# A change to a kernel

A Trainium2 kernel in raw Bass. Each change is traced through the code before it is run; then its result is given, and at the end why.

## The inputs

From the reference program:

~~~python
kernel_name = 'mk_gps_d1_gnn_r16_01db31'
~~~

The reference program's inputs, by name, type and shape:

~~~text
x: float32 [3125, 256]
src: int32 [53125]
dst: int32 [53125]
edge_weight: float32 [53125]
L0_gnn_W: float32 [256, 256]
L0_gnn_b: float32 [256]
L0_mix_Wq: float32 [256, 256]
L0_mix_Wk: float32 [256, 256]
L0_mix_Wv: float32 [256, 256]
L0_mix_Wm: float32 [256, 256]
L0_mix_W1: float32 [512, 512]
L0_mix_W2: float32 [512, 256]
L0_mix_g1: float32 [256]
L0_mix_b1: float32 [256]
L0_mix_g2: float32 [256]
L0_mix_b2: float32 [256]
L0_ffn_gate_w: float32 [256, 16]
L0_ffn_gate_b: float32 [16]
L0_ffn_w1: float32 [16, 256, 512]
L0_ffn_w2: float32 [16, 256, 512]
L0_ffn_w3: float32 [16, 512, 256]
~~~

## The kernel

This version passes the check below. Parts that the changes do not touch are left out, as marked.

~~~python
import math
from contextlib import ExitStack
import concourse.bass as bass
from concourse import mybir
ALU = mybir.AluOpType
ACT = mybir.ActivationFunctionType
F32 = mybir.dt.float32
BF16 = mybir.dt.bfloat16
I32 = mybir.dt.int32
AX = mybir.AxisListType.X
DVE = (mybir.EngineType.DVE,)
PE = (mybir.EngineType.PE,)
# ... lines 13 to 18 left out
def gps_layer(nc, x, src, dst, edge_weight, gnn_W, gnn_b, Wq, Wk, Wv, Wm, W1, W2, g1, b1, g2, b2,
# ... lines 20 to 26 left out
    NG = 13
    COLS = -(-E // P)
    GE = COLS // NG
    GT = GE
    LAST_ROW = E - (P - 1) * COLS
    BINS = NT
    CROSS = BINS - 1
    STEPS = GT + CROSS
    FIELDS = 7
    LOW = 64
    CH = 8
    CHUNKS = GE // CH
    GC = 4
    EVEN = P - 16
    ROUND = LAST // 16 * 16
# ... lines 42 to 48 stand in the diff
    UNITS = GT // 2 + PAIRS
    HID = W1.shape[1]
# ... lines 51 to 53 left out
    EHC = EH // P
# ... lines 55 to 58 left out
    assert NG == (NT + 1) // 2 and NT == U * TURNS and GE * NG == COLS and 0 < LAST_ROW <= COLS and ETILES % WS == 0
    assert N <= LOW * LOW
    assert NT % YS == 1 and NT // YS == 6 and 2 * KC * HID == 2 * YS * C and GE % CH == 0 and GT % GC == 0 and CROSS % 2 == 0 and CROSS <= 32 and GT % BATCH == 0 and CROSS % BATCH == 0
# ... lines 62 to 64 left out
    with ExitStack() as ctx:
        def sb(name, shape, dt=F32):
            return ctx.enter_context(nc.sbuf_tensor(name, shape, dt))
        def sem(name):
            return ctx.enter_context(nc.semaphore(name))
# ... lines 70 to 77 left out
        before = sb("before", [P, P])
        after = sb("after", [P, P])
# ... lines 80 to 114 left out
        assert CROSS == 3 * BATCH and 5 * COLS <= CROSS * P
# ... lines 116 to 119 left out
        pieces = sb("pieces", [P, COLS // 2, FIELDS, 2], BF16)
        piece = [pieces[:, :, f, :] for f in range(FIELDS)]
# ... lines 122 to 143 left out
        ends = sb("ends", [BINS, 1])
# ... lines 145 to 147 left out
        tile_no = sb("tile_no", [GT, 1])
        listT = sb("listT", [GT, P])
        met_first = sb("met_first", [GT, CROSS])
# ... lines 151 to 153 left out
        parts = sb("parts", [P, 3, GT])
# ... lines 155 to 204 left out
        psum = ctx.enter_context(nc.psum_tensor("psum", [P, 8 * 512], F32))
        bank = [psum[:, i * 512:(i + 1) * 512] for i in range(8)]
        cross_before, ends_col, ends_row, bins_of_tiles, in_order = (
            bank[7][:, 0:BINS], bank[7][0:BINS, 32:33], bank[7][0:GT, 40:40 + BINS], bank[7][:, 72:72 + GT],
            bank[7][:, 104:104 + FIELDS * GT])
        turned_list, picked_list = bank[7][0:GT, 352:352 + P], bank[7][:, 480:480 + CROSS]
        edges_padded, edges_loaded, weights_loaded, first_weights, zero_pad = sem("edges_padded"), sem("edges_loaded"), sem("weights_loaded"), sem("first_weights"), sem("zero_pad")
        gnn_loaded, late_weights = sem("gnn_loaded"), sem("late_weights")
        consts_ready, var_ready, std_ready, xn_ready, y_stored = sem("consts_ready"), sem("var_ready"), sem("std_ready"), sem("xn_ready"), [sem(f"y_stored{h}") for h in range(2)]
        x_loaded = [sem(f"x_loaded{i}") for i in range(TURNS)]
        gnn_turned, gnnT_ready = sem("gnn_turned"), sem("gnnT_ready")
        xn_turned, xnT_kept, y_made, y_kept, k_made, k_exp, k_ready = (
            sem("xn_turned"), sem("xnT_kept"), sem("y_made"), sem("y_kept"), sem("k_made"), sem("k_exp"), sem("k_ready"))
        xk_added, keys_summed, xk_ready, kv_made, kvd_ready = sem("xk_added"), sem("keys_summed"), sem("xk_ready"), sem("kv_made"), sem("kvd_ready")
        base_ready, biases_loaded = sem("base_ready"), sem("biases_loaded")
        counts_ready, prefix_ready, record_ready, reordered, list_ready = sem("counts_ready"), sem("prefix_ready"), sem("record_ready"), sem("reordered"), sem("list_ready")
        hot_ready, met, evicted, rows_named = sem("hot_ready"), sem("met"), sem("evicted"), sem("rows_named")
        scaled = sem("scaled")
        cross_hot_ready, d_root = sem("cross_hot_ready"), sem("d_root")
        list_kept, list_turned, listT_kept, list_picked, picks_kept = (
            sem("list_kept"), sem("list_turned"), sem("listT_kept"), sem("list_picked"), sem("picks_kept"))
        gathered = [[sem(f"gathered{h}_{q}") for q in range(GT // GC)] for h in range(2)]
        slot_hot_ready = sem("slot_hot_ready")
        d_q, d_exp, d_elu, d_att, d_msg = sem("d_q"), sem("d_exp"), sem("d_elu"), sem("d_att"), sem("d_msg")
        d_msgT, d_msgT_kept, d_merged, d_n1 = sem("d_msgT"), sem("d_msgT_kept"), sem("d_merged"), sem("d_n1")
        d_n1T, d_n1T_kept, d_hidden, d_relu, d_down, d_down_read = (
            sem("d_n1T"), sem("d_n1T_kept"), sem("d_hidden"), sem("d_relu"), sem("d_down"), sem("d_down_read"))
        d_var, d_std = [sem(f"d_var{n}") for n in range(2)], [sem(f"d_std{n}") for n in range(2)]
        n3_ready, n3_stored, n3_turned, n3T_kept, gated, gate_made, gate_kept = sem("n3_ready"), sem("n3_stored"), sem("n3_turned"), sem("n3T_kept"), sem("gated"), sem("gate_made"), sem("gate_kept")
        logits_neg, exp_ready, choice_counts, choice_prefix, slots_ready = sem("logits_neg"), sem("exp_ready"), sem("choice_counts"), sem("choice_prefix"), sem("slots_ready")
        etiles_made, row_numbers, tile_numbers = sem("etiles_made"), sem("row_numbers"), sem("tile_numbers")
        places_made, tokens_summed, tokens_ready = sem("places_made"), sem("tokens_summed"), sem("tokens_ready")
        e_weights = [sem(f"e_weights{s}") for s in range(WS)]
        e_rows = [sem(f"e_rows{s}") for s in range(WS)]
        e_turned, e_feat, e_h1, e_h2, e_silu, e_hidden, e_out, e_out_sb = (
            sem("e_turned"), sem("e_feat"), sem("e_h1"), sem("e_h2"), sem("e_silu"), sem("e_hidden"), sem("e_out"), sem("e_out_sb"))
        e_saved = [sem(f"e_saved{s}") for s in range(WS)]
        chosen_back, out_ready, out_written = [sem(f"chosen_back{i}") for i in range(TURNS)], sem("out_ready"), sem("out_written")
        def pair_of(i):
            return list(range(2 * i, min(2 * i + 2, NT)))
# ... lines 245 to 258 left out
        def _(sp):
# ... lines 260 to 313 left out
            up, down = ((e_w1, ew1, KC), (e_w2, ew2, KC)), ((e_w3, ew3, EHC),)
# ... lines 315 to 352 left out
        def _(act):
            act.sem_inc(e_silu, 2)
            act.wait_ge(consts_ready, 1)
            def x_roots(i):
                own = slice(i % TURNS * U, (i % TURNS + 1) * U)
                act.wait_ge(var_ready, i + 1)
                act.activation(x_root[:, 0, own], x_stat[:, own, 7], ACT.Sqrt, bias=epsc[:, 0:1]).then_inc(std_ready, 1)
            def cross_hot(g, b):
                act.wait_ge(picks_kept, g + 1)
                if g >= 1:
                    act.wait_ge(met, (g - 1) * STEPS + GT + (b + 1) * BATCH)
                its = slice(b * BATCH, (b + 1) * BATCH)
                for j in range(BATCH):
                    act.activation(cross_hots[:, b * BATCH + j, :], iota[:, :], ACT.Abs, bias=picked[g % 2][:, b * BATCH + j:b * BATCH + j + 1])
                act.drain()
                act.activation(cross_hots[:, its, :], cross_hots[:, its, :], ACT.Relu, scale=-1.0, bias=1.0).then_inc(cross_hot_ready, 1)
            def first_scaled(i):
# ... lines 370 to 373 left out
                last.then_inc(d_n1, 1)
            def keep_list(g):
                act.wait_ge(list_turned, g + 1)
                act.activation(listT[:, :], turned_list, ACT.Copy).then_inc(listT_kept, 1)
# ... lines 378 to 395 left out
            def exp_keys(t):
# ... lines 397 to 401 left out
                act.activation(k_neg[:, t % KC, :], k_neg[:, t % KC, :], ACT.Exp, scale=-1.0).then_inc(k_exp, 1)
# ... lines 403 to 415 left out
            act.preload_act_table(ACT.Exp)
            for t in range(NT):
                exp_keys(t)
                if t == 13:
                    keep_list(0)
            def query_exp(i):
                act.wait_ge(d_q, i + 1)
                w = KC * len(pair_of(i)) * P
                act.activation(q_neg[:, 0:w], bank[5][:, 0:w], ACT.Relu, scale=-1.0)
                act.drain()
                act.activation(q_neg[:, 0:w], q_neg[:, 0:w], ACT.Exp, scale=-1.0).then_inc(d_exp, 1)
            def message_turned(i):
                act.wait_ge(d_msgT, i + 1)
                w = len(pair_of(i)) * P
                act.activation(feat[:, :, 0:w], bank[4][:, 0:KC * w].rearrange("p (k c) -> p k c", k=KC), ACT.Copy).then_inc(d_msgT_kept, 1)
            def std(n, i):
                act.wait_ge(d_var[n], i + 1)
                w = len(pair_of(i))
                act.activation(stat[:, n, 0:w, 8], stat[:, n, 0:w, 7], ACT.Sqrt, bias=epsc[:, 0:1]).then_inc(d_std[n], 1)
            def n1_turned(i):
                act.wait_ge(d_n1T, i + 1)
                w = len(pair_of(i)) * P
# ... lines 438 to 441 left out
            def hidden_relu(i, half):
                act.wait_ge(d_hidden, 2 * i + half + 1)
                w = len(pair_of(i)) * P
                act.activation(relu_h[:, 2 * half:2 * half + 2, 0:w], bank[5 + half][:, 0:2 * w].rearrange("p (m c) -> p m c", m=2),
                               ACT.Relu).then_inc(d_relu, 1)
            def scale_rows(g, q):
                h = g % 2
                act.wait_ge(gathered[h][q], 16 * GC * (g // 2 + 1))
                for t in range(q * GC, (q + 1) * GC):
                    last = act.activation(rows[h][:, t, :], rows[h][:, t, :], ACT.Copy, scale=weight[h][:, t:t + 1])
                last.then_inc(scaled, 1)
            scale_rows(0, 0)
            act.wait_ge(xk_added, NT)
            act.activation(XK[:, :, :], bank[5][:, :].rearrange("p (k c) -> p k c", k=KC), ACT.Copy).then_inc(xk_ready, 1)
            scale_rows(0, 1)
            query_exp(0)
            act.preload_act_table(ACT.Sqrt)
            act.wait_ge(weights_loaded, 16 * 8)
            for g in range(NG):
                more = g + 1 < NG
                if g == 0:
                    scale_rows(0, 2)
                    keep_list(1)
                    scale_rows(0, 3)
                    message_turned(0)
                    scale_rows(0, 4)
                    std(0, 0)
                    first_scaled(0)
                    scale_rows(0, 5)
# ... lines 471 to 505 stand in the diff
                    act.wait_ge(gate_made, t // 4 - 1)
                act.activation(n3T[:, t % 8, :], bank[t % 4][:, 0:C], ACT.Copy).then_inc(n3T_kept, 1)
# ... lines 508 to 524 left out
            act.preload_act_table(ACT.Exp)
            act.wait_ge(logits_neg, 1)
            act.activation(logits[:, :, :], logits[:, :, :], ACT.Exp).then_inc(exp_ready, 1)
# ... lines 528 to 530 left out
            act.preload_act_table(ACT.Silu)
# ... lines 532 to 539 left out
        def _(pool):
# ... lines 541 to 563 left out
            pool.iota(tile_no[:, :], [[0, 1]], base=0, channel_multiplier=1, allow_small_or_imprecise_dtypes=True)
# ... lines 565 to 586 left out
            def gather(g):
                h = g % 2
                pool.wait_ge(list_ready, g + 1)
# ... lines 590 to 593 left out
                for t in range(GT):
                    if g == 0:
                        pool.wait_ge(xk_added, min(9 + t // 2, NT))
                    if g >= 1 and (g - 1) * STEPS + STEPS * t // GT > 0:
                        pool.wait_ge(met, (g - 1) * STEPS + STEPS * t // GT)
# ... lines 599 to 602 left out
            for g in range(NG):
# ... lines 604 to 621 left out
        def _(pe):
            for s in (e_turned, e_h1, e_h2, e_out):
                pe.sem_inc(s, 2)
# ... lines 625 to 631 stand in the diff
                pe.matmul(ends_row, ones[:, 0:GT], count_end, start=True, stop=True)
                pe.matmul(ends_col, count_end, ones[:, 0:1], start=True, stop=True).then_inc(prefix_ready, 1)
            def reorder(g, k):
                pe.wait_ge(record_ready, g * CHUNKS + k + 1)
                pe.wait_ge(slot_hot_ready, g * CHUNKS + k + 1)
                if k == 0:
                    pe.matmul(bins_of_tiles, ones[0:BINS, :], meets[:, :], start=True, stop=True)
                for c in range(CH):
                    last = pe.matmul(in_order, in_slot[k % 2][:, c // 2, :, c % 2], record[k % 2][:, c // 2, :, :, c % 2].rearrange("p f t -> p (f t)"),
                                     start=(k == 0 and c == 0), stop=(k == CHUNKS - 1 and c == CH - 1))
                last.then_inc(reordered, 1)
            def turn_list(g):
                pe.wait_ge(list_kept, g + 1)
                pe.transpose(turned_list, node[g % 2], ident[:, :]).then_inc(list_turned, 1)
            def pick_list(g):
                pe.wait_ge(listT_kept, g + 1)
                pe.wait_ge(list_ready, g + 1)
                pe.matmul(picked_list, listT[:, :], met_first[:, :], start=True, stop=True)\
                    .then_inc(list_picked, 1)
# ... lines 651 to 689 left out
            prefix(0)
            pe.wait_ge(first_weights, 32)
            pe.wait_ge(y_kept, NT)
            for t in range(NT + 3):
# ... lines 694 to 697 left out
                if t in (4, 6, 8, 10):
                    reorder(0, (t - 4) // 2)
                if t == 13:
                    turn_list(0)
                if t == 15:
                    pick_list(0)
                if t == 17:
                    prefix(1)
                if t in (22, 23, 25, 27):
                    reorder(1, (22, 23, 25, 27).index(t))
# ... lines 708 to 716 left out
            def query(i):
                w = len(pair_of(i)) * P
                if i >= 1:
                    pe.wait_ge(d_relu, 2 * i - 1)
                for m in range(KC):
                    for k in range(KC):
                        last = pe.matmul(bank[5][:, m * w:(m + 1) * w], wq[:, k, m * P:(m + 1) * P], xnT[:, k, 2 * i * P:2 * i * P + w],
                                         start=(k == 0), stop=(k == KC - 1))
                last.then_inc(d_q, 1)
            def attend(i):
                w = len(pair_of(i)) * P
# ... lines 728 to 732 left out
                for j in range(len(pair_of(i))):
# ... lines 734 to 737 left out
            def turn_tok(i, produced, done):
                w = len(pair_of(i)) * P
                pe.wait_ge(produced, i + 1)
                if i >= 1:
                    pe.wait_ge(d_down_read, 2 * i)
                for j in range(len(pair_of(i))):
                    for k in range(KC):
                        last = pe.transpose(bank[4][:, k * w + j * P:k * w + (j + 1) * P], tok[:, j, k * P:(k + 1) * P], ident[:, :])
                last.then_inc(done, 1)
            def merge(i):
                pe.wait_ge(d_msgT_kept, i + 1)
                if i == 0:
                    pe.wait_ge(late_weights, 48)
                for j in range(len(pair_of(i))):
                    for k in range(KC):
                        last = pe.matmul(bank[5][:, j * C:(j + 1) * C], feat[:, k, j * P:(j + 1) * P], wm[:, k, :],
                                         start=(k == 0), stop=(k == KC - 1))
                last.then_inc(d_merged, 1)
            def hidden(i, m):
                w = len(pair_of(i)) * P
# ... lines 758 to 765 left out
            def down(i, j):
                if j == 0:
                    pe.wait_ge(d_relu, 2 * i + 2)
                for k in range(HC):
                    last = pe.matmul(bank[4][:, j * C:(j + 1) * C], relu_h[:, k, j * P:(j + 1) * P], w2[:, k, :],
# ... lines 771 to 816 stand in the diff
                _, row_of = nc.values_load_multi_w_load_instructions(
                    cross_row[h][0:1, :], engines=PE, min_val=0, max_val=GT - 1,
                    skip_runtime_bounds_check_because="tiles are clipped when the list is made")
                pe.sem_inc(rows_named, 1)
                for t in range(GT):
                    if t % GC == 0:
                        pe.wait_ge(scaled, (g * GT + t) // GC + 1)
                    if t % BATCH == 0:
                        pe.wait_ge(hot_ready, (g * GT + t) // BATCH + 1)
                    if t % 2 == 0 and g * UNITS + t // 2 >= RING:
# ... lines 827 to 833 stand in the diff
                        pe.wait_ge(cross_hot_ready, (g * CROSS + b) // BATCH + 1)
                    if b % 2 == 0:
                        pe.wait_ge(evicted, evictions_before(g, unit))
# ... lines 837 to 843 stand in the diff
                add_up(g)
            def turn_n3(t):
# ... lines 846 to 936 left out
        def _(dve):
# ... lines 938 to 961 left out
            def mark_bins(g):
                dve.tensor_tensor(in_bin[:, :, :], edges_of(bin_b, g).unsqueeze(1).to_broadcast([P, BINS, GE]),
# ... lines 964 to 970 stand in the diff
                dve.wait_ge(prefix_ready, g + 1)
                dve.scalar_tensor_tensor(places, cross_before.unsqueeze(2).to_broadcast([P, BINS, GE]), -1.0, places,
# ... lines 973 to 1006 stand in the diff
                own = pieces[:, first:first + CH // 2, :, :].rearrange("p a f b -> p (a f) b")
                tiles = in_tile[:, :, :, :].rearrange("p a t b -> p a (t b)")
                dve.tensor_tensor(record[k % 2][:, :, :, :, :].rearrange("p a f t b -> p a f (t b)"),
                                  tiles.unsqueeze(2).to_broadcast([P, CH // 2, FIELDS, 2 * GT]),
                                  own.unsqueeze(2).to_broadcast([P, CH // 2 * FIELDS, GT, 2]), ALU.mult).then_inc(record_ready, 1)
            def mark_slots(g, k):
                if g * CHUNKS + k >= 2:
                    dve.wait_ge(reordered, g * CHUNKS + k - 1)
                whole = [P, CH // 2, P, 2]
                two = place_b[:, 1, k * CH:(k + 1) * CH].rearrange("p (a b) -> p a b", b=2)
# ... lines 1017 to 1032 stand in the diff
                dve.tensor_copy(bin_of[h][:, :], bins_of_tiles[0:1, :])
# ... lines 1034 to 1059 stand in the diff
                    skip_runtime_bounds_check_because="a tile's first edge lies in a bin")
                return its_bin
            def keep_picked(g):
                dve.wait_ge(list_picked, g + 1)
                dve.tensor_tensor(picked[g % 2][:, :], bin_base[:, :], picked_list, ALU.subtract).then_inc(picks_kept, 1)
# ... lines 1065 to 1118 left out
            keep_picked(0)
# ... lines 1120 to 1132 left out
            def hot_batch(g, t):
                first = (g * GT + t) % HOTS
                dve.tensor_tensor(hot[:, first:first + BATCH, :], iota[:, :].unsqueeze(1).to_broadcast([P, BATCH, P]),
                                  node_in_bin[g % 2][:, t:t + BATCH].unsqueeze(2).to_broadcast([P, BATCH, P]), ALU.is_equal).then_inc(hot_ready, 1)
            def evict_row(g, t, its_bin):
                own = agg[:, bass.ds(its_bin, 1), :].rearrange("p t c -> p (t c)")
                dve.wait_ge(met, g * STEPS + (t | 1) + 1)
                dve.wait_ge(evicted, g * EVICTS + t)
                dve.tensor_tensor(own, bank_of(g, t // 2)[:, (t % 2) * C:(t % 2 + 1) * C], own, ALU.add).then_inc(evicted, 1)
            def evict_pair(g, a):
                own = agg[:, 2 * a + 1:2 * a + 3, :].rearrange("p t c -> p (t c)")
                dve.wait_ge(met, g * STEPS + GT + 2 * a + 2)
                dve.wait_ge(evicted, g * EVICTS + GT + a)
                dve.tensor_tensor(own, bank_of(g, GT // 2 + a), own, ALU.add).then_inc(evicted, 1)
            def keys_and_values():
# ... lines 1148 to 1157 left out
            def query_elu(i):
                w = KC * len(pair_of(i)) * P
                dve.wait_ge(d_exp, i + 1)
                dve.scalar_tensor_tensor(q_elu[:, 0:w], bank[5][:, 0:w], 0.0, q_neg[:, 0:w], ALU.max, ALU.add).then_inc(d_elu, 1)
            def message_sums(i):
                n = len(pair_of(i))
                dve.wait_ge(d_att, i + 1)
# ... lines 1165 to 1175 stand in the diff
                for m in range(KC):
                    last = dve.scalar_tensor_tensor(
# ... lines 1178 to 1180 left out
                if j == len(pair_of(i)) - 1:
                    last.then_inc(d_msg, 1)
            def pair_stats(n, i, produced, b):
                dve.wait_ge(produced, i + 1)
# ... lines 1185 to 1191 stand in the diff
            def pair_root(n, i):
# ... lines 1193 to 1312 stand in the diff
            its_bin = first_bins
            for g in range(NG):
# ... lines 1315 to 1345 left out
            for c, chosen in ((0, hot1), (1, hot2)):
# ... lines 1347 to 1354 left out
                dve.tensor_tensor(chosen, iota_e, wide_of(pick), ALU.is_equal)
# ... lines 1356 to 1489 left out
            for i in range(TURNS):
                dve.wait_ge(chosen_back[i], 16 if i < TURNS - 1 else 48)
                for c in range(2):
                    for j in range(U):
                        t = i * U + j
                        done = dve.scalar_tensor_tensor(agg[:, t, :], backs[i][:, c, j, :], gates[:, c, t:t + 1], agg[:, t, :], ALU.mult, ALU.add)
# ... lines 1496 to 1519 left out
~~~

## The check

Each version is built for the chip and then run in the instruction-level simulator with its race detector on. The run must end, and the outputs must be finite and agree with the reference within bounds. A version can fail by a data race, a semaphore race, a deadlock, NaN or inf, wrong values, a read of memory that it has not written, or a refusal by the build. The simulator fills memory that was never written with NaN and refuses most reads of bytes that still belong to an earlier tile.

## Change 1, to the kernel above

~~~diff
--- before.py
+++ after.py
@@ -42,7 +42,6 @@
     YS = 4
     BATCH = 8
     HOTS = 2 * BATCH
-    LEAD = 6
     PAIRS = CROSS // 2
     EVICTS = GT + PAIRS
     RING = 4
@@ -471,35 +470,45 @@
                     n1_turned(0)
                     scale_rows(0, 6)
                     scale_rows(0, 7)
-                if g >= 1:
-                    scale_rows(g, 6)
+                    cross_hot(0, 0)
+                    scale_rows(1, 0)
+                    cross_hot(0, 1)
+                    hidden_relu(0, 0)
+                    scale_rows(1, 1)
+                    scale_rows(1, 2)
+                    cross_hot(0, 2)
+                    hidden_relu(0, 1)
+                    act.preload_act_table(ACT.Exp)
+                    query_exp(1)
+                    act.preload_act_table(ACT.Sqrt)
+                    std(1, 0)
+                else:
+                    message_turned(g)
+                    if more:
+                        keep_list(g + 1)
                     scale_rows(g, 7)
+                    cross_hot(g, 0)
                     std(0, g)
-                if g >= 1 and more:
-                    keep_list(g + 1)
-                if g >= 1:
+                    if more:
+                        scale_rows(g + 1, 0)
                     first_scaled(g)
+                    if more:
+                        scale_rows(g + 1, 1)
                     n1_turned(g)
-                cross_hot(g, 0)
+                    cross_hot(g, 1)
+                    hidden_relu(g, 0)
+                    if more:
+                        act.preload_act_table(ACT.Exp)
+                        query_exp(g + 1)
+                        act.preload_act_table(ACT.Sqrt)
+                    hidden_relu(g, 1)
+                    cross_hot(g, 2)
+                    if more:
+                        scale_rows(g + 1, 2)
+                    std(1, g)
                 if more:
-                    scale_rows(g + 1, 0)
-                cross_hot(g, 1)
-                hidden_relu(g, 0)
-                if more:
-                    scale_rows(g + 1, 1)
-                    scale_rows(g + 1, 2)
-                cross_hot(g, 2)
-                hidden_relu(g, 1)
-                if more:
-                    act.preload_act_table(ACT.Exp)
-                    query_exp(g + 1)
-                    act.preload_act_table(ACT.Sqrt)
-                std(1, g)
-                if more:
-                    scale_rows(g + 1, 3)
-                    scale_rows(g + 1, 4)
-                    scale_rows(g + 1, 5)
-                    message_turned(g + 1)
+                    for q in (3, 4, 5, 6):
+                        scale_rows(g + 1, q)
             def turned(t):
                 act.wait_ge(n3_turned, t + 1)
                 if t >= 8 and t % 4 == 0:
@@ -625,7 +634,9 @@
             pe.wait_ge(consts_ready, 1)
             def prefix(g):
                 pe.wait_ge(counts_ready, g + 1)
-                if g >= 1:
+                if g >= 3:
+                    pe.wait_ge(list_kept, g)
+                elif g >= 1:
                     pe.wait_ge(picks_kept, g)
                 pe.matmul(cross_before, before[:, :], count_end, start=True, stop=False)
                 pe.matmul(cross_before, after[:, :], count_begin, start=False, stop=True)
@@ -771,46 +782,71 @@
                                      start=(k == 0), stop=(k == HC - 1))
                 if j == len(pair_of(i)) - 1:
                     last.then_inc(d_down, 1)
+            def beside_first(step):
+                if step == 3:
+                    attend(0)
+                if step == 4:
+                    turn_list(1)
+                if step == 9:
+                    turn_tok(0, d_msg, d_msgT)
+                if step == 12:
+                    merge(0)
+                if step == 13:
+                    pick_list(1)
+                if step == 19:
+                    turn_tok(0, d_n1, d_n1T)
+                if step == 20:
+                    prefix(2)
+                if step == 21:
+                    hidden(0, 0)
+                if step == 22:
+                    hidden(0, 2)
+                if step == 23:
+                    hidden(0, 1)
+                if step == 25:
+                    query(1)
+                if step == 29:
+                    hidden(0, 3)
+                if step == 34:
+                    down(0, 0)
+                if step == 35:
+                    down(0, 1)
+                if step == 49:
+                    attend(1)
+                if step in (33, 40, 46, 54):
+                    reorder(2, (33, 40, 46, 54).index(step))
             def beside(g, step):
                 sorts, more = g + 2 < NG, g + 1 < NG
-                if g == 0 and step == 3:
-                    attend(0)
-                if step == (9 if g == 0 else 1):
+                if step == 0 and sorts:
+                    prefix(g + 2)
+                if step == 3:
                     turn_tok(g, d_msg, d_msgT)
                 if step == 4 and more:
                     turn_list(g + 1)
-                if step == (12 if g == 0 else 5):
+                if step == 7:
                     merge(g)
-                if step == 13 and more:
+                if step == 9 and more:
                     pick_list(g + 1)
-                if step == (19 if g == 0 else 15):
+                if step == 19:
                     turn_tok(g, d_n1, d_n1T)
-                if step == (21 if g == 0 else 19):
+                if step == 22:
                     hidden(g, 0)
-                if step == 20 and sorts:
-                    prefix(g + 2)
-                if step == (23 if g == 0 else 21):
+                if step == 23:
                     hidden(g, 1)
-                if step == 22:
+                if step == 25:
                     hidden(g, 2)
-                if step == 25 and more:
+                if step == 26 and more:
                     query(g + 1)
-                if step == 29:
+                if step == 28:
                     hidden(g, 3)
-                if step == 33 and sorts:
-                    reorder(g + 2, 0)
+                if step in (20, 24, 29, 32) and sorts:
+                    reorder(g + 2, (20, 24, 29, 32).index(step))
                 if step == 34:
                     down(g, 0)
                 if step == 35 and len(pair_of(g)) == 2:
                     down(g, 1)
-                if step == 40 and sorts:
-                    reorder(g + 2, 1)
-                if step == 46 and sorts:
-                    reorder(g + 2, 2)
-                if step == 49 and more:
+                if step == 40 and more:
                     attend(g + 1)
-                if step == 54 and sorts:
-                    reorder(g + 2, 3)
             def add_up(g):
                 h = g % 2
                 pe.wait_ge(list_ready, g + 1)
@@ -827,7 +863,10 @@
                         pe.wait_ge(evicted, evictions_before(g, t // 2))
                     pe.matmul(bank_of(g, t // 2)[:, (t % 2) * C:(t % 2 + 1) * C], hot[:, (g * GT + t) % HOTS, :], rows[h][:, t, :],
                               start=True, stop=True).then_inc(met, 1)
-                    beside(g, t)
+                    if g == 0:
+                        beside_first(t)
+                    else:
+                        beside(g, t)
                 for b in range(CROSS):
                     unit = GT // 2 + b // 2
                     if b % BATCH == 0:
@@ -837,7 +876,10 @@
                     pe.matmul(bank_of(g, unit)[:, (b % 2) * C:(b % 2 + 1) * C], cross_hots[:, b, :],
                               rows[h][:, bass.ds(row_of[b], 1), :].rearrange("p t c -> p (t c)"),
                               start=True, stop=True).then_inc(met, 1)
-                    beside(g, GT + b)
+                    if g == 0:
+                        beside_first(GT + b)
+                    else:
+                        beside(g, GT + b)
             pe.wait_ge(weights_loaded, 16 * 8)
             query(0)
             for g in range(NG):
@@ -964,7 +1006,6 @@
                                   bin_no[:, :, :], ALU.is_equal)
             def count_marks(g):
                 flat = in_bin[:, :, :].rearrange("p b c -> p (b c)")
-                dve.drain()
                 dve.tensor_tensor_scan(count[:, 1:1 + BINS * GE], flat, flat, 0.0, ALU.add, ALU.max).then_inc(counts_ready, 1)
             places = count[:, 1:1 + BINS * GE].rearrange("p (b c) -> p b c", c=GE)
             def add_prefix(g):
@@ -973,34 +1014,37 @@
                                          ALU.add, ALU.add)
                 dve.tensor_copy(ends[:, :], ends_col)
             def mask_places(g):
-                dve.drain()
                 dve.tensor_tensor(places, places, in_bin[:, :, :], ALU.mult)
                 dve.tensor_scalar(meets[:, :], tile_start[:, :], ends[:, 0:1], None, ALU.is_ge)
             def sum_places(g):
-                dve.drain()
                 with nc.allow_low_precision(reason="each sum is one whole number and zeros"):
                     dve.tensor_reduce(place_i[:, 0, :], places.rearrange("p b c -> p c b"), AX, ALU.add)
             def split_places(g):
-                dve.drain()
                 dve.tensor_scalar(place_i[:, 1, :], place_i[:, 0, :], 7, None, ALU.arith_shift_right)
                 dve.tensor_scalar(place_i[:, 2, :], place_i[:, 0, :], P - 1, None, ALU.bitwise_and)
-                dve.drain()
+            def keep_places(g):
                 dve.tensor_copy(place_b[:, :, :], place_i[:, 1:3, :])
             def count_bins(g):
                 mark_bins(g)
+                dve.drain()
                 count_marks(g)
             def find_places(g):
-                for part in (add_prefix, mask_places, sum_places, split_places):
-                    part(g)
+                add_prefix(g)
+                dve.drain()
+                mask_places(g)
+                dve.drain()
+                sum_places(g)
+                dve.drain()
+                split_places(g)
+                dve.drain()
+                keep_places(g)
             def mark_tiles(g, k):
                 own = slice(k * CH, (k + 1) * CH)
-                dve.drain()
                 whole = [P, CH // 2, GT, 2]
                 two = place_b[:, 0, own].rearrange("p (a b) -> p a b", b=2)
                 dve.tensor_tensor(in_tile[:, :, :, :], two.unsqueeze(2).to_broadcast(whole), tile_of[:, :, :].unsqueeze(1).to_broadcast(whole),
                                   ALU.is_equal)
             def make_record(g, k):
-                dve.drain()
                 if g * CHUNKS + k >= 2:
                     dve.wait_ge(reordered, g * CHUNKS + k - 1)
                 first = (g * GE + k * CH) // 2
@@ -1017,16 +1061,18 @@
                 dve.tensor_tensor(in_slot[k % 2][:, :, :, :], two.unsqueeze(2).to_broadcast(whole), slot_no[:, :, :].unsqueeze(1).to_broadcast(whole),
                                   ALU.is_equal).then_inc(slot_hot_ready, 1)
             def make_records(g, k):
+                dve.drain()
                 mark_tiles(g, k)
                 mark_slots(g, k)
+                dve.drain()
                 make_record(g, k)
+            in_fields = in_order.rearrange("p (f t) -> p f t", f=FIELDS)
+            def read_parts(g):
+                dve.wait_ge(reordered, (g + 1) * CHUNKS)
+                dve.tensor_copy(parts[:, :, :], in_fields[:, 1:FIELDS:2, :])
             def read_list(g):
                 h = g % 2
-                dve.wait_ge(reordered, (g + 1) * CHUNKS)
-                dve.drain()
-                part = in_order.rearrange("p (f t) -> p f t", f=FIELDS)
-                dve.tensor_copy(parts[:, :, :], part[:, 1:FIELDS:2, :])
-                dve.drain()
+                part = in_fields
                 dve.tensor_tensor(node[h], part[:, 0, :], parts[:, 0, :], ALU.add)
                 dve.tensor_tensor(gather_i[h][:, :], part[:, 2, :], parts[:, 1, :], ALU.add)
                 dve.tensor_tensor(weight[h], part[:, 4, :], parts[:, 2, :], ALU.add)
@@ -1034,26 +1080,33 @@
                 dve.tensor_copy(start_i[:, 0, :], ends_row[:, 0:CROSS])
             def place_list(g):
                 h = g % 2
-                dve.drain()
                 dve.tensor_tensor(weight[h], in_order[:, 6 * GT:7 * GT], weight[h], ALU.add)
                 dve.scalar_tensor_tensor(node_in_bin[h][:, :], bins_of_tiles, -float(P), node[h], ALU.mult, ALU.add)\
                     .then_inc(list_kept, 1)
                 dve.tensor_scalar(start_i[:, 1, :], start_i[:, 0, :], 7, None, ALU.arith_shift_right)
                 dve.tensor_scalar(start_i[:, 2, :], start_i[:, 0, :], P - 1, None, ALU.bitwise_and)
             def clip_starts(g):
-                dve.drain()
                 dve.tensor_scalar(start_i[:, 2, :], start_i[:, 2, :], 0.0, float(GT), ALU.is_equal, ALU.mult)
                 dve.tensor_scalar(cross_row[g % 2][:, :], start_i[0:1, 1, :], float(GT - 1), None, ALU.min)
             def drop_whole(g):
-                dve.drain()
                 dve.tensor_tensor(start_i[:, 3, :], start_i[:, 1, :], start_i[:, 2, :], ALU.max)
             def mark_starts(g):
-                dve.drain()
-                dve.tensor_scalar(met_first[:, :], start_i[:, 3, :], tile_no[:, 0:1], None, ALU.is_equal)
-                dve.drain().then_inc(list_ready, 1)
+                dve.tensor_scalar(met_first[:, :], start_i[:, 3, :], tile_no[:, 0:1], None, ALU.is_equal).then_inc(list_ready, 1)
+            def end_list(g):
+                dve.drain()
+                clip_starts(g)
+                dve.drain()
+                drop_whole(g)
+                dve.drain()
+                mark_starts(g)
             def make_list(g):
-                for part in (read_list, place_list, clip_starts, drop_whole, mark_starts):
-                    part(g)
+                dve.drain()
+                read_parts(g)
+                dve.drain()
+                read_list(g)
+                dve.drain()
+                place_list(g)
+                end_list(g)
             def bins_named(g):
                 _, its_bin = nc.values_load_multi_w_load_instructions(
                     bin_of[g % 2][0:1, :], engines=DVE, min_val=0, max_val=BINS - 1,
@@ -1165,11 +1218,10 @@
                 for j in range(n):
                     both = bank[5 + j][:, 0:KC * (P + HPC)].rearrange("p (m c) -> p m c", m=KC)
                     dve.tensor_scalar(tiny[:, j, 0:KC * HPC].rearrange("p (m a) -> p m a", m=KC), both[:, :, P:P + HPC], ATT_EPS, None, ALU.add)
-                dve.drain()
+            def message_shares(i):
+                n = len(pair_of(i))
                 dve.reciprocal(tiny[:, 2:2 + n, 0:KC * HPC], tiny[:, 0:n, 0:KC * HPC])
             def message(i, j):
-                if j == 0:
-                    dve.drain()
                 if j >= len(pair_of(i)):
                     return
                 both = bank[5 + j][:, 0:KC * (P + HPC)].rearrange("p (m c) -> p m c", m=KC)
@@ -1185,7 +1237,6 @@
                 for j in range(len(pair_of(i))):
                     dve.bn_stats(stat[:, n, j, 0:6], bank[b][:, j * C:(j + 1) * C])
             def pair_moments(n, i):
-                dve.drain()
                 for j in range(len(pair_of(i))):
                     last = dve.bn_aggr(stat[:, n, j, 6:8], stat[:, n, j, 0:6])
                 last.then_inc(d_var[n], 1)
@@ -1193,120 +1244,188 @@
                 w = len(pair_of(i))
                 dve.wait_ge(d_std[n], i + 1)
                 dve.reciprocal(stat[:, n, 0:w, 9], stat[:, n, 0:w, 8])
-                dve.drain()
             def first_root(i):
                 pair_root(0, i)
+                dve.drain()
                 w = len(pair_of(i))
                 dve.scalar_tensor_tensor(stat[:, 0, 0:w, 10], stat[:, 0, 0:w, 6], -1.0, stat[:, 0, 0:w, 9], ALU.mult, ALU.mult).then_inc(d_root, 1)
             def centre(i, j):
-                if j == 0:
-                    pair_root(1, i)
                 if j < len(pair_of(i)):
                     dve.scalar_tensor_tensor(tok[:, j, :], bank[4][:, j * C:(j + 1) * C], stat[:, 1, j, 6:7], g2r[:, :],
                                              ALU.subtract, ALU.mult).then_inc(d_down_read, 1)
             def add_dense(i, j):
                 if j < len(pair_of(i)):
                     t = 2 * i + j
-                    dve.drain()
                     dve.scalar_tensor_tensor(agg[:, t, :], tok[:, j, :], stat[:, 1, j, 9:10], agg[:, t, :], ALU.mult, ALU.add)
+            def beside_first(step):
+                if step == 1:
+                    keys_and_values()
+                    query_elu(0)
+                if step == 4:
+                    message_sums(0)
+                    dve.drain()
+                    message_shares(0)
+                    dve.drain()
+                if step in (5, 6):
+                    message(0, step - 5)
+                if step == 11:
+                    mark_bins(2)
+                    keep_picked(1)
+                if step == 13:
+                    dve.drain()
+                    count_marks(2)
+                    pair_stats(0, 0, d_merged, 5)
+                if step == 14:
+                    dve.drain()
+                    pair_moments(0, 0)
+                if step == 16:
+                    first_root(0)
+                if step == 17:
+                    add_prefix(2)
+                if step == 18:
+                    dve.drain()
+                    mask_places(2)
+                if step == 19:
+                    dve.drain()
+                    sum_places(2)
+                if step == 20:
+                    dve.drain()
+                    split_places(2)
+                    dve.drain()
+                    keep_places(2)
+                if step in (21, 27, 31, 37):
+                    dve.drain()
+                    mark_tiles(2, (21, 27, 31, 37).index(step))
+                if step in (24, 30, 36, 43):
+                    dve.drain()
+                    make_record(2, (24, 30, 36, 43).index(step))
+                if step in (26, 29, 38, 44):
+                    mark_slots(2, (26, 29, 38, 44).index(step))
+                if step == 36:
+                    pair_stats(1, 0, d_down, 4)
+                if step == 37:
+                    dve.drain()
+                    pair_moments(1, 0)
+                if step == 39:
+                    query_elu(1)
+                if step == 40:
+                    mark_bins(3)
+                if step == 42:
+                    pair_root(1, 0)
+                    centre(0, 0)
+                if step == 43:
+                    centre(0, 1)
+                if step == 45:
+                    dve.drain()
+                    add_dense(0, 0)
+                    add_dense(0, 1)
+                    dve.drain()
+                if step == 47:
+                    count_marks(3)
+                if step == 50:
+                    hot_batch(1, 0)
+                    message_sums(1)
+                    dve.drain()
+                    message_shares(1)
+                if step == 51:
+                    dve.drain()
+                    message(1, 0)
+                if step == 53:
+                    message(1, 1)
+                if step == 54:
+                    read_parts(2)
+                    dve.drain()
+                    read_list(2)
+                if step == 55:
+                    dve.drain()
+                    place_list(2)
+                    end_list(2)
                     dve.drain()
             def beside(g, step):
-                sorts, more = g + 2 < NG, g + 1 < NG
-                if g == 0:
-                    if step == 1:
-                        keys_and_values()
-                        query_elu(0)
-                    if step == 4:
-                        message_sums(0)
-                    if step in (5, 6):
-                        message(0, step - 5)
-                if g >= 1 and step == 0 and more:
-                    clip_starts(g + 1)
-                if g >= 1 and step == 2 and more:
-                    drop_whole(g + 1)
-                if g >= 1 and step == 3 and more:
-                    mark_starts(g + 1)
-                if step == (13 if g == 0 else 4):
+                sorts, more, counts = g + 2 < NG, g + 1 < NG, g + 3 < NG
+                if step == 0 and sorts:
+                    add_prefix(g + 2)
+                if step == 2 and sorts:
+                    mask_places(g + 2)
+                if step == 4 and sorts:
+                    sum_places(g + 2)
+                if step == 6 and sorts:
+                    split_places(g + 2)
+                if step == 8 and sorts:
+                    keep_places(g + 2)
+                if step == 9:
                     pair_stats(0, g, d_merged, 5)
-                if step == (14 if g == 0 else 5):
+                if step in (10, 14, 19, 23) and sorts:
+                    mark_tiles(g + 2, (10, 14, 19, 23).index(step))
+                if step == 11:
                     pair_moments(0, g)
-                if step == (16 if g == 0 else 7):
-                    first_root(g)
-                if step == 11 and sorts:
-                    mark_bins(g + 2)
                 if step == 11 and more:
                     keep_picked(g + 1)
-                if step == 13 and sorts:
-                    count_marks(g + 2)
-                if step == 17 and sorts:
-                    add_prefix(g + 2)
-                if step == 18 and sorts:
-                    mask_places(g + 2)
-                if step == 19 and sorts:
-                    sum_places(g + 2)
-                if step == 20 and sorts:
-                    split_places(g + 2)
-                if step == 21 and sorts:
-                    mark_tiles(g + 2, 0)
-                if step == 24 and sorts:
-                    make_record(g + 2, 0)
-                if step == 26 and sorts:
-                    mark_slots(g + 2, 0)
-                if step == 27 and sorts:
-                    mark_tiles(g + 2, 1)
-                if step == 29 and sorts:
-                    mark_slots(g + 2, 1)
-                if step == 30 and sorts:
-                    make_record(g + 2, 1)
-                if step == 31 and sorts:
-                    mark_tiles(g + 2, 2)
-                if step == 36 and sorts:
-                    make_record(g + 2, 2)
-                if step == 36:
+                if step in (12, 16, 21, 25) and sorts:
+                    make_record(g + 2, (12, 16, 21, 25).index(step))
+                if step in (13, 18, 22, 26) and sorts:
+                    mark_slots(g + 2, (13, 18, 22, 26).index(step))
+                if step == 15:
+                    first_root(g)
+                if step == 28 and more:
+                    hot_batch(g + 1, 0)
+                if step == 30 and counts:
+                    mark_bins(g + 3)
+                if step == 33 and counts:
+                    count_marks(g + 3)
+                if step == 35 and more:
+                    query_elu(g + 1)
+                if step == 35 and sorts:
+                    read_parts(g + 2)
+                if step == 37:
                     pair_stats(1, g, d_down, 4)
-                if step == 37 and sorts:
-                    mark_tiles(g + 2, 3)
-                if step == 38 and sorts:
-                    mark_slots(g + 2, 2)
-                if step == 37:
+                if step == 39 and sorts:
+                    read_list(g + 2)
+                if step == 41:
                     pair_moments(1, g)
-                if step == 39 and more:
-                    query_elu(g + 1)
-                if step == 42:
+                if step == 43 and sorts:
+                    place_list(g + 2)
+                if step == 43 and more:
+                    message_sums(g + 1)
+                if step == 45:
                     centre(g, 0)
-                if step == 43 and sorts:
-                    make_record(g + 2, 3)
-                if step == 44 and sorts:
-                    mark_slots(g + 2, 3)
-                if step == 43:
+                    pair_root(1, g)
+                if step == 47 and sorts:
+                    clip_starts(g + 2)
+                if step == 47 and more:
+                    message_shares(g + 1)
+                if step == 47:
                     centre(g, 1)
-                if step == 45:
-                    add_dense(g, 0)
-                if step == 48:
-                    add_dense(g, 1)
-                if step == 50 and more:
-                    message_sums(g + 1)
-                if step == 51 and more:
+                if step in (49, 51):
+                    meets_pair = 2 * g + (step - 49) // 2 in range(step - 31, step - 27)
+                    if meets_pair:
+                        dve.drain()
+                    add_dense(g, (step - 49) // 2)
+                    if meets_pair:
+                        dve.drain()
+                if step == 51 and sorts:
+                    drop_whole(g + 2)
+                if step == 53 and more:
                     message(g + 1, 0)
-                if step == 53 and more:
+                if step == 55 and more:
                     message(g + 1, 1)
-                if step == 54 and sorts:
-                    read_list(g + 2)
                 if step == 55 and sorts:
-                    place_list(g + 2)
+                    mark_starts(g + 2)
             def add_up(g, its_bin):
                 if g == 0:
                     hot_batch(0, 0)
                 for step in range(STEPS):
-                    ahead = g * STEPS + step + LEAD
-                    if ahead % BATCH == 0 and ahead < NG * STEPS and ahead % STEPS < GT:
-                        hot_batch(ahead // STEPS, ahead % STEPS)
+                    if step in (2, 8, 18):
+                        hot_batch(g, 8 * (2, 8, 18).index(step) + 8)
                     if step < GT:
                         evict_row(g, step, its_bin[step])
                     elif step % 2 == 1:
                         evict_pair(g, (step - GT) // 2)
-                    beside(g, step)
-                    if g + 1 < NG and step == 34:
+                    if g == 0:
+                        beside_first(step)
+                    else:
+                        beside(g, step)
+                    if g + 1 < NG and step == GT + 1:
                         its_bin = bins_named(g + 1)
                 return its_bin
             dve.wait_ge(base_ready, 1)
~~~

### Trace

1. The diff, hunk by hunk.
- `LEAD` is removed. `hot_batch` now runs at DVE steps 2, 8, 18, and a group's first batch runs in the group before.
- ACT: the per-group order of `scale_rows`, `cross_hot`, `keep_list`, relus and `query_exp` is rewritten.
- PE `prefix`: for g >= 3 the wait on `picks_kept` becomes one on `list_kept`.
- PE: `beside_first` is for group 0. In later groups `beside` moves `prefix(g+2)` to step 0, `pick_list` to 9, the reorders to 20, 24, 29, 32, and `attend` to 40.
- DVE: drains leave the helpers. Group 0 places them by hand, and later groups rely on step distance.
- DVE: in later groups `add_dense` moves to steps 49 and 51, with drains only under `meets_pair`.
- `bins_named` moves from step 34 to `GT + 1`.

2. Sizes. The printed reorder tuples have four chunks and `CH = 8`, so GE = GT = 32, which matches `scale_rows` up to q = 7 with `GC = 4`. `NT % YS == 1 and NT // YS == 6` gives NT = 25. Hence CROSS = 24, STEPS = 56, PAIRS = 12, EVICTS = 44, UNITS = 28.

3. Does moving `prefix(g+2)` to step 0 starve it? It needs `counts_ready` g+3. `count_marks(g+2)` runs in group g-1 at step 33, or at group 0's step 47 for list 3. It also needs `list_kept` >= g+2, from `place_list(g+1)` at step 43 of g-1, or step 55 of group 0 for list 2. Both lie in the earlier group, so there is no cycle. For `prefix(2)` in group 0, `picks_kept` 2 and `counts_ready` 3 come from DVE steps 11 and 13. The PE waits at its step 20, and its own lead over the DVE is at most the ring, so `met` for those DVE steps is already out.

4. Accumulation in bank 7. `in_order` adds over four chunks, and a start flag in between would clear its bits. In later groups the PE order is prefix 0, turn 4, pick 9, reorders 20 to 32. In group 0 it is 4, 13, 20, then 33 to 54. No start falls between a list's reorders. Closed.

5. `hot_batch` slots: (g*32+t) % 16. At step 2 batch t = 8 overwrites the slots of the previous group's t = 24; at step 8 batch 16 overwrites t = 0 to 7, and `evict_row` 7 has already waited for `met` g*56+8. At step 18 batch 24 overwrites t = 8 to 15, met by then. At step 28 the next group's batch 0 overwrites t = 16 to 23, met too. At PE t = 8, `hot_ready` needs the batch from DVE step 2, whose preceding evicts need only met up to 4. Closed.

6. Without drains, what orders the DVE with itself? The VectorE page of the Trainium skill warns that the pipeline flush between ops does not make a same-engine read-after-write safe. `evict_row` waits `evicted >= g*EVICTS+t`, which is the previous eviction's completion. An op at row step s is followed by the evict of s+1, and the evict of s+2 waits for that one, so two row steps suffice. In the pair half only odd steps evict, so four are needed.

7. Chains against that rule. Places: 0, 2, 4, 6, 8, then `mark_tiles` at 10. Each tile, record pair has distance two: 10→12, 14→16, 19→21, 23→25. List: 35, 39, 43, 47, 51, 55, all four apart. Statistics: 9→11 and 37→41. Message: 43→47→53. Centre and root at 45, first add at 49; centre 1 at 47, second add at 51. `mark_bins` 30 → `count_marks` 33: evict 31, then `evict_pair` at 33 waits for the evict of 31, issued after. These hold.

8. `add_dense` also updates `agg`, which evictions write. Does `meets_pair` catch every meeting? The evict at odd step s has a = (s-32)//2 and writes tiles 2a+1 and 2a+2, that is s-32 and s-31. The next evict, at s+2, writes s-30 and s-29. So the tiles that need drains are s-32 to s-29. The code has `range(step - 31, step - 27)`, which is s-31 to s-28.

9. By hand. Step 49: evictions write 17, 18 and then 19, 20; the test covers 18 to 21, and the added tile 2g is even, so 18 and 20 are caught. Step 51: a = 9 writes 19, 20, then a = 10 writes 21, 22; the test covers 20 to 23, and the added tile 2g+1 is odd. Tile 21 is caught; tile 19 is not.

10. Tile 19 is g = 9. `evict_pair(9, 9)` issues `dve.tensor_tensor(own, ...)` into `agg[:, 19:21, :]`. `beside(9, 51)` has nothing before `add_dense(9, 1)` at that step, since `message`, `drop_whole` and the rest of step 51 come later or at other steps. 2*9+1 = 19 is not in `range(20, 24)`, so `meets_pair` is false. `add_dense` then reads and writes `agg[:, 19, :]` with neither a drain nor a wait. The wait in `evict_pair` itself covers only the eviction of step 49. This is a read-after-write on consecutive VectorE instructions that nothing orders; the old helper drained before and after.

11. Another place: bank 7 at the head of a group. For g >= 1 `add_prefix(g+2)` reads `cross_before` at DVE step 0, and PE `turn_list(g+1)` writes `turned_list` in the same bank at PE step 4. `turn_list` waits only `list_kept`, met in g-1. At t = 4 the ring of four needs evictions of group g-1 only, and `turn_tok` at step 3 waits `d_msg` from step 55 of g-1. The body of `evictions_before` is left out, so a stricter count is not excluded; as far as printed, nothing orders the pair. The PSUM page says TensorE and VectorE on one bank and quadrant collide even on disjoint columns. `evict_row` waiting for `(t | 1) + 1` shows this kernel guarding by bank. From t = 8 on, `hot_ready` from DVE step 2 orders the PE, so `pick_list` at 9 is covered.

12. ACT `keep_list(g+1)` reads the same bank after `list_turned`, with the same missing order against `add_prefix`. This strengthens step 11.

13. Weighing. No deadlock was found; the waits in steps 3 and 5 close. Two unordered accesses stand. The bank 7 pair would be met first, at group 1, though its certainty rests on an unprinted helper. The `agg` tile 19 pair in group 9 is fixed by printed arithmetic on every schedule. Both are the same class, so the forecast is that the race detector stops this version with a data race.

Verdict before the run: it fails with a data race (chance of passing: 8 in 100).

### Result

The version failed with a data race.

~~~text
PsumBankConflict: PSUM bank conflict (core 0): DVE READ(psum) and the earlier PE WRITE(psum) both use PSUM bank 7, partitions 0-31, and nothing orders them: the earlier instruction is PE instruction #447 and engine DVE is only synchronized with PE instructions through #439.
Prior Instruction I-5202 :  PE Matmult wait:S[list_kept]>=3 out=[dt.float32@psum_set+3936:[[4096, 32], [1, 128]]] in=[dt.float32@ident_set:[[128, 128], [1, 128]], dt.float32@listed0_set:[[64, 128], [1, 32]]] start_tensor_calc=True stop_tensor_calc=True is_transpose=True tile_size=(128, 32) tile_position=(0, 0)  update:S[list_turned]++1
Current Instruction I-11583 : DVE TensorScalarPtr wait:S[prefix_ready]>=4 out=[dt.float32@count_set+1:[[801, 128], [1, 800]]] in=[dt.float32@psum_set+3584:[[4096, 128], [1, 25], [0, 32]], -1, dt.float32@count_set+1:[[801, 128], [1, 800]]] op0=AluOpType.add reverse0=False op1=AluOpType.add reverse1=False apply_transpose=False is_tensor_scalar_addr=False is_scalar_tensor_tensor=True is_tensor_tensor_scan=False negate_second_output=False 
~~~

## Trying a fix

Step 11 found it: `list_kept>=3` marks PE `turn_list(2)`, instruction #447, and `prefix_ready>=4` marks DVE `add_prefix(3)`, both in group 1; DVE is synchronized only through #439. The patch also mends the `meets_pair` bound of steps 8 to 10.

~~~diff
--- before.py
+++ after.py
@@ -823,4 +823,5 @@
                     turn_tok(g, d_msg, d_msgT)
                 if step == 4 and more:
+                    pe.wait_ge(evicted, g * EVICTS + 2)
                     turn_list(g + 1)
                 if step == 7:
@@ -1398,5 +1399,5 @@
                     centre(g, 1)
                 if step in (49, 51):
-                    meets_pair = 2 * g + (step - 49) // 2 in range(step - 31, step - 27)
+                    meets_pair = 2 * g + (step - 49) // 2 in range(step - 32, step - 27)
                     if meets_pair:
                         dve.drain()
~~~

`evict_row(g, 1)` raises `evicted` to `g * EVICTS + 2` and is queued after `add_prefix`, so PE writes bank 7 only after both prefix reads. It needs `met` 2 and the prefix of step 0, both earlier on PE, so no cycle appears. The widened range drains tile 19 at step 51 and keeps every old drain. A later race that the first stop hid, likely in left-out code, remains the risk. Chance of passing: 77 in 100.

The patched version passed the check.

The run confirms that the added wait orders the reported pair; no version was run on a chip. It cures the fault and leaves `prefix` and `add_prefix` at step 0. It makes PE step 4 wait for `evict_row(g, 1)`, also in group 11, where no `add_prefix` runs. The `meets_pair` hunk follows from arithmetic but was not tested alone. Its range keeps tile 23 at step 51, where the exact bound would not.

## Why change 1 failed

The deciding rule is on the PSUM page of the Trainium skill: a TensorE write and a VectorE read are kept apart by bank and quadrant, so different columns do not help.

Before the change, `prefix` ran at PE step 20, after the turn at step 4. Its `prefix_ready` ordered the turn before the read, and the reorder at step 33 waited for `record_ready`.

On a chip an overlap would be harmful: the page measures a hardware error and wrong reads for such a pair.

The trace in hindsight. The forecast before the run was right, and step 11 decided it. That step rested on the left-out `evictions_before`; the result settles the doubt.

Step 5 is false in "need only met up to 4": the batch at step 2 comes before `evict_row` 2, so the value is 2. Step 11 is false for the failing group in "`d_msg` from step 55 of g-1": for g = 1 it is step 53 of group 0. Neither affects the finding.

The `agg` fault of steps 8 to 10 recounts correctly. The failing run stopped before it, so no run showed it. In the patched version the range at step 51 is 19 to 23. The ACT read in step 12 was not reported; the wait before `turn_list` orders it too.

To carry over. When a matmul and the VectorE read of its result move ahead of another TensorE write to the same PSUM bank and quadrant, check that this later write waits for the read to finish, even if its columns differ.
